# A change to a kernel

A Trainium2 kernel in raw Bass. Each change is traced through the code before it is run; then its result is given, and at the end why.

## The inputs

From the reference program:

~~~python
kernel_name = 'mk_adaln_ffn_d2_seqx_r8_21e392'
~~~

The reference program's inputs, by name, type and shape:

~~~text
x: float32 [128, 32, 512]
cond_128: float32 [128, 128]
fside_S_0: float32 [32]
L0_cond_weight: float32 [32, 8, 9]
L0_cond_c_weight: float32 [32, 128]
L0_ffn_W_base: float32 [512, 512]
L0_ffn_b_base: float32 [512]
L0_ffn_W_router: float32 [8, 512]
L0_ffn_A: float32 [8, 16, 512]
L0_ffn_B: float32 [8, 512, 16]
L1_cond_W0: float32 [128, 128]
L1_cond_b0: float32 [128]
L1_cond_W1: float32 [128, 128]
L1_cond_b1: float32 [128]
L1_cond_W2: float32 [128, 8]
L1_cond_b2: float32 [8]
L1_cond_weight: float32 [8, 32, 32, 1]
L1_cond_bias_k: float32 [8, 32]
L1_ffn_W_base: float32 [512, 512]
L1_ffn_b_base: float32 [512]
L1_ffn_W_router: float32 [8, 512]
L1_ffn_A: float32 [8, 16, 512]
L1_ffn_B: float32 [8, 512, 16]
~~~

## The kernel

This version passes the check below. Parts that the changes do not touch are left out, as marked.

~~~python
import numpy as np
import concourse.bass as bass
from concourse import mybir
from contextlib import ExitStack
F32 = mybir.dt.float32
F32R = mybir.dt.float32r
U32 = mybir.dt.uint32
ALU = mybir.AluOpType
ACT = mybir.ActivationFunctionType
AX = mybir.AxisListType
P = 128
N, C, D = 128, 32, 512
SPT = P // C
TILES = N // SPT
TAPS, GROUPS = 9, 4
PH = 16
NB = D // PH
CG = C // GROUPS
REACH = PH // 2
PAIRS = GROUPS // 2
XCOLS = GROUPS + PAIRS
QUART = 4
KT = D // P
assert NB * SPT == P and CG * PH == P and PH == QUART * KT
E, R = 8, 16
ER = E * R
AR = ER + E
SCALING = 2.0
LORA = SCALING / 2
ATT = 2 * N + 2 * E
FIRST_KS, LAST_KS = slice(0, 2), slice(2, 4)
HI, LO = 0, 1
DH = D // 2
OUT = slice(AR, AR + DH)
SPLITS = [(HI, HI), (HI, LO), (LO, HI)]
LAST = TILES - 1
LOOP_FROM = 3
UNROLL = 3
MOVES = QUART * SPT
POOL_MOVES = [(1, 0), (1, 1), (1, 2), (1, 3), (3, 1)]
ROUNDS = (TILES - 2 - LOOP_FROM) // UNROLL
assert LOOP_FROM + ROUNDS * UNROLL == TILES - 2
LINKS = [4, 5]
IOTA = slice(AR + DH, AR + DH + 2 * E)
EQUAL = slice(IOTA.stop, IOTA.stop + 2 * E)
WEIGHED = slice(EQUAL.stop, EQUAL.stop + 2 * E)
PACK = {"condT": N, "cw": C, "W0": P, "W1": P, "W2": E, "side": C, "b0": 1, "b1": 1,
        "b2": E, "ident": P, "iota": E, "own": SPT * E}
def build(nc, d):
    ctx = ExitStack()
    with ctx:
        def sb(name, shape, dt=F32):
            return ctx.enter_context(nc.sbuf_tensor(name, shape, dt))
        def bank(name):
            return ctx.enter_context(nc.psum_tensor(name, [P, 512], F32))
        def sem(name):
            return ctx.enter_context(nc.semaphore(name))
        conv_w = sb("conv_w", [P, XCOLS, P])
        wa_raw = [sb(f"wa_raw{y}", [P, KT, AR + DH]) for y in range(2)]
        wb_raw = [sb(f"wb_raw{y}", [P, KT, DH]) for y in range(2)]
        lb_raw = [sb(f"lb_raw{y}", [P, D]) for y in range(2)]
# ... lines 62 to 65 left out
        pack = sb("pack", [P, sum(PACK.values())])
# ... lines 67 to 69 left out
        some_cond = sb("some_cond", [P, 4, P])
# ... lines 71 to 84 left out
        x_first = sb("x_first", [P, XCOLS, P])
        x_raw = sb("x_raw", [P, XCOLS, P])
# ... lines 87 to 89 left out
        y0 = sb("y0", [P, D])
        y_first = sb("y_first", [P, KT, P])
        y_raw = sb("y_raw", [P, D])
# ... lines 93 to 109 left out
        ps_conv, ps_t0 = bank("ps_conv"), bank("ps_t0")
        ps_mix = ctx.enter_context(nc.psum_tensor("ps_mix", [P, 2, 512], F32))
        ps_out = [ctx.enter_context(nc.psum_tensor(f"ps_out{y}", [P, 2, 512], F32)) for y in range(2)]
# ... lines 113 to 115 left out
        l_wa, l_wb, l_lb, l_bias = ([sem(f"l_{n}{y}") for y in range(2)] for n in ("wa", "wb", "lb", "bias"))
        l_conv, l_pack, l_kern = sem("l_conv"), sem("l_pack"), sem("l_kern")
        bias_stored, l_bias_conv = sem("bias_stored"), sem("l_bias_conv")
        y_stored, y_loaded = sem("y_stored"), sem("y_loaded")
        x_loaded, tok_loaded, stored = sem("x_loaded"), sem("tok_loaded"), sem("stored")
# ... lines 121 to 124 left out
        cond_ready, cond_more, cb_mm, cb_ready = sem("cond_ready"), sem("cond_more"), sem("cb_mm"), sem("cb_ready")
        x_first_loaded, pool_moved = sem("x_first_loaded"), sem("pool_moved")
# ... lines 127 to 130 left out
        mix_first = sem("mix_first")
        names = ["xb", "conv", "y0", "x1", "x1b", "mix", "passed", "bb", "out"]
        s = {n: sem("s_" + n) for n in names}
        iota_ready = [sem("iota_ready0"), sem("iota_ready1")]
        for n in ["ar", "top", "half", "wts", "hw", "hwt", "hwh", "hwl", "yh", "yl", "base", "b", "route"]:
            s[n] = [sem(f"s_{n}{y}") for y in range(2)]
        last_half, bias_added = sem("last_half"), sem("bias_added")
        def need(eng, semaphore, value):
            if isinstance(value, int) and value <= 0:
                return
            eng.wait_ge(semaphore, value)
        def stages(eng, step, last_step=None):
            def at(t):
                (step if t < LAST - 1 else last_step or step)(t, lambda k: 0 <= t + k < TILES)
            for t in range(2, LOOP_FROM):
                at(t)
            with eng.Fori(0, ROUNDS) as i:
                t = i * UNROLL + LOOP_FROM
                for j in range(UNROLL):
                    step(t + j, lambda k: True)
            at(LAST - 1)
        def turned(y, t):
            return ps_hwT[1] if isinstance(t, int) and t in (0, LAST) else ps_hwT[y]
        def out_banks(y, t):
            return ps_out[0] if isinstance(t, int) and t == LAST else ps_out[y]
        def features(y, t, part):
            return yT[0][part] if isinstance(t, int) and t == LAST else yT[y][part]
        def by_sample(t):
            return y_raw[:, :].rearrange("p (n k c) -> p n k c", n=SPT, c=C)
        def by_part(part):
            return yT[0][part][:, :, :].rearrange("p k (n c) -> p n k c", c=C)
        def first_move(q, n):
            return (y_first[q * NB:(q + 1) * NB, :, n * C:(n + 1) * C],
                    y0_first[n * NB:(n + 1) * NB, q * P:(q + 1) * P].rearrange("p (k c) -> p k c", c=C))
        def mixed():
            return ps_mix[:, 0, :].rearrange("p (k t) -> p k t", t=P)
        def mixing(t):
            return mix[:, bass.ds(t * SPT, SPT), :].rearrange("p a b -> p (a b)")
        def mixing_half(q):
            return mix_nat[:, q * 512:(q + 1) * 512], (ps_mix[:, 0, :], ps_out[1][:, 1, :])[q]
        block = ctx.enter_context(nc.Block())
        @block.sync
        def _(sp):
            def load_x(t):
                need(sp, s["conv"], t)
                sp.dma_start(x_raw[:, :, :], d["x_phase"][t]).then_inc(x_loaded, 16)
            def store_y(t):
                sp.wait_ge(s["y0"], t + 1)
                sp.dma_start(d["y_scratch"][t].rearrange("q p x -> p q x"),
                             y0[:, :].rearrange("p (q x) -> p q x", q=QUART)).then_inc(y_stored, 16)
            def load_y(t):
                sp.wait_ge(y_stored, t * 16)
                sp.dma_start(y_raw[:, :], d["y_scratch"][t].rearrange("q (b n) x -> (q b) (n x)", n=SPT)
                             ).then_inc(y_loaded, 16)
            def load_weights(y):
                sp.dma_start(wa_raw[y][:, :, :], d[f"wa{y}"]).then_inc(l_wa[y], 16)
                sp.dma_start(wb_raw[y][:, :, :], d[f"wb{y}"]).then_inc(l_wb[y], 16)
            def load_tok(t):
                need(sp, s["xb"], t)
                sp.dma_start(x_tok[:, :], d["x_tok"][t]).then_inc(tok_loaded, 16)
            sp.dma_start(conv_w[:, :, :], d["conv_w"]).then_inc(l_conv, 16)
            sp.dma_start(x_first[:, :, :], d["x_phase"][0]).then_inc(x_first_loaded, 16)
            sp.dma_start(pack[:, :], d["pack"]).then_inc(l_pack, 16)
            sp.dma_start(x_raw[:, :, :], d["x_phase"][1]).then_inc(x_loaded, 16)
            load_weights(0)
            sp.dma_start(lb_raw[0][:, :], d["lb0"]).then_inc(l_lb[0], 16)
            sp.dma_start(kern_sb[:, :], d["kern"]).then_inc(l_kern, 16)
            sp.dma_start(bk_sb[:, :], d["bk"]).then_inc(l_kern, 16)
            load_tok(0)
            sp.dma_start(bias[0][:, :], d["bias0"]).then_inc(l_bias[0], 16)
            sp.dma_start(wa_raw[1][:, :, :], d["wa1"]).then_inc(l_wa[1], 16)
            sp.dma_start(lb_raw[1][:, :], d["lb1"]).then_inc(l_lb[1], 16)
            sp.dma_start(bias[1][:, :], d["bias1"]).then_inc(l_bias[1], 16)
            load_x(2)
            store_y(1)
            sp.dma_start(wb_raw[1][:, :, :], d["wb1"]).then_inc(l_wb[1], 16)
            load_tok(1)
            load_y(1)
            sp.wait_ge(cb_ready, 3)
            sp.dma_start(d["bias_scratch"], some_bias[:, 3, :]).then_inc(bias_stored, 16)
            sp.wait_ge(mix_zero, 1)
            sp.wait_ge(mix_nat_ready, 2)
            for n in range(SPT):
                sp.dma_start(mix[n * C:(n + 1) * C, n, :],
                             mix_nat[n:n + 1, :].rearrange("p (i o) -> p i o", o=C)).then_inc(mix_first, 16)
            sp.wait_ge(bias_stored, 16)
            def load_conv_bias(n):
                sp.dma_start(conv_bias[n::SPT, :, :],
                             d["bias_scratch"][n * TILES:(n + 1) * TILES, :].unsqueeze(0).to_broadcast([NB, TILES, C])
                             ).then_inc(l_bias_conv, 16)
            load_conv_bias(0)
            load_conv_bias(1)
            load_x(3)
            store_y(2)
            load_conv_bias(2)
            load_conv_bias(3)
            sp.dma_start(d["scratch"], mix_nat[:, :]).then_inc(mix_stored, 16)
            load_y(2)
            sp.wait_ge(mix_stored, 16)
            for j in range(SPT):
                sp.dma_start(mix[j * C:(j + 1) * C, SPT + j::SPT, :],
                             d["scratch"][SPT + j::SPT, :].rearrange("t (i o) -> i t o", o=C)).then_inc(mix_loaded, 16)
            def store(t, result=res):
                sp.wait_ge(s["out"], t + 1)
                sp.dma_start(d["out"][t], result[:, :]).then_inc(stored, 16)
            def step(t, has):
                if has(2):
                    load_x(t + 2)
                load_tok(t + 1)
                if has(-2):
                    store(t - 2)
                if has(2):
                    store_y(t + 2)
                    load_y(t + 2)
            load_tok(2)
            store_y(3)
            load_y(3)
            stages(sp, step)
            store(LAST - 2)
            store(LAST - 1)
            for half in range(2):
                sp.wait_ge(s["out"], LAST + 1 + half)
                sp.dma_start(d["out"][LAST][:, half * DH:(half + 1) * DH],
                             res_last[:, half * DH:(half + 1) * DH]).then_inc(stored, 16)
            sp.wait_ge(stored, 16 * (TILES + 1))
        @block.tensor
        def _(pe):
            mm = nc.tensor.matmul
            def conv(t):
                first = isinstance(t, int) and t == 0
                if first:
                    pe.wait_ge(l_conv, 16)
                x = x_first if first else x_raw
                need(pe, s["y0"], t)
                if first:
                    pe.wait_ge(x_first_loaded, 16)
                else:
                    pe.wait_ge(x_loaded, 16 * t)
                for g in range(GROUPS):
                    mm(ps_conv[:, g * P:(g + 1) * P], x[:, g, :], conv_w[:, g, :], start=(g == 0), stop=False,
                       skip_group_check=True)
                for pair in range(PAIRS):
                    out = ps_conv[:, 2 * pair * P:2 * (pair + 1) * P].rearrange("p (g x) -> p g x", g=2)
                    last = mm(out[:, :, P // 2:], x[:, GROUPS + pair, :],
                              conv_w[:, GROUPS + pair, :].rearrange("p (g x) -> p g x", g=2),
                              start=False, stop=True, skip_group_check=True)
                last.then_inc(s["conv"], 1)
            def first_product_0(before_last):
                pe.wait_ge(l_wa[0], 16)
                pe.wait_ge(moved, MOVES - len(POOL_MOVES))
                pe.wait_ge(pool_moved, len(POOL_MOVES))
                for k in range(KT):
                    if k == KT - 1:
                        before_last()
                    last = mm(ps_out[0][:, 0, 0:AR + DH], y_first[:, k, :], wa_raw[0][:, k, :],
                              start=(k == 0), stop=(k == KT - 1), skip_group_check=True)
                last.then_inc(s["ar"][0], 1)
            def second_product_0():
                pe.wait_ge(l_wb[0], 16)
                for k in range(KT):
                    last = mm(ps_out[0][:, 1, OUT], y_first[:, k, :], wb_raw[0][:, k, :],
                              start=(k == 0), stop=False, skip_group_check=True)
                last.then_inc(s["base"][0], 1)
            def first_product(y, t, before_low=None):
                opens = isinstance(t, int) and t == 1 - y
                if opens:
                    pe.wait_ge(wa_hi[y], 2)
                    if y == 1:
                        pe.wait_ge(mix_nat_ready, 2)
                if not (y == 1 and isinstance(t, int) and t == LAST):
                    need(pe, s["x1"] if y == 0 else s["out"], t)
                pe.wait_ge(s["yh"][y], t + y)
                for n, (dp, wp) in enumerate(SPLITS):
                    if wp == LO and opens:
                        pe.wait_ge(wa_lo[y], 2)
                    if dp == LO:
                        if before_low:
                            before_low()
                        pe.wait_ge(s["yl"][y], t + y)
                    for k in range(KT):
                        last = mm(out_banks(y, t)[:, 0, 0:AR + DH], features(y, t, dp)[:, k, :], wa[y][:, wp, k, :],
                                  start=(n == 0 and k == 0), stop=(n == len(SPLITS) - 1 and k == KT - 1),
                                  skip_group_check=True)
                last.then_inc(s["ar"][y], 1)
            def second_product(y, t, before_low=None):
                if isinstance(t, int) and t == 1 - y:
                    pe.wait_ge(wb_hi[y], 1)
                    pe.wait_ge(wb_lo[y], 1)
                for n, (dp, wp) in enumerate(SPLITS):
                    if dp == LO and before_low:
                        before_low()
                    for k in range(KT):
                        last = mm(out_banks(y, t)[:, 1, OUT], features(y, t, dp)[:, k, :], wb[y][:, wp, k, :],
                                  start=(n == 0 and k == 0), stop=False, skip_group_check=True)
                last.then_inc(s["base"][y], 1)
            def turn_hw(y, t):
                pe.wait_ge(s["hw"][y], t + 1)
                if y == 1 and isinstance(t, int) and t == 0:
                    pe.wait_ge(sums_ready, 2)
                mm(turned(y, t), hw[y][:, :], ident, is_transpose=True,
                   start=(y == 1 or isinstance(t, int) and t in (0, LAST)), stop=True,
                   skip_group_check=True).then_inc(s["hwt"][y], 1)
            def b_product(y, t):
                if isinstance(t, int) and t == 0:
                    pe.wait_ge(lb_hi[y], 1)
                    pe.wait_ge(lb_lo[y], 1)
                pe.wait_ge(s["hwh"][y], t + 1)
                for half in range(2):
                    for n, (dp, wp) in enumerate(SPLITS):
                        if half == 0 and dp == LO:
                            pe.wait_ge(s["hwl"][y], t + 1)
                        last = mm(out_banks(y, t)[:, half, OUT], hwT[y][dp][:, :],
                                  lb_w[y][:, wp, half * DH:(half + 1) * DH],
                                  start=False, stop=(n == len(SPLITS) - 1), skip_group_check=True)
                    if half == 0 and y == 1 and isinstance(t, int) and t == LAST:
                        last.then_inc(last_half, 1)
                last.then_inc(s["b"][y], 1)
            def mix_product(t):
                need(pe, s["yl"][1], t)
                pe.wait_ge(s["x1"], t + 1)
                if isinstance(t, int) and t < 2:
                    pe.wait_ge(mix_first if t == 0 else mix_loaded, 16 * SPT)
                for k in range(KT):
                    last = mm(ps_mix[:, 0, k * P:(k + 1) * P], x1[:, k * P:(k + 1) * P], mixing(t), start=True, stop=True)
                last.then_inc(s["mix"], 1)
            def keep_busy(count):
                pe.wait_ge(zeros_ready, 1)
                for _ in range(count):
                    mm(ps_out[0][:, 0, :], zeros[:, 0:P], zeros[:, :], start=True, stop=True)
            def biases_product(n, cond):
                return mm(ps_t0[:, (n + 4) * C:(n + 5) * C], cond, cw_sb, start=True, stop=True)
            keep_busy(9)
            conv(0)
            pe.wait_ge(l_pack, 16)
            mm(ps_mix[:, 1, 0:N], w0_sb, condT, start=True, stop=True).then_inc(mlp_mm, 1)
            pe.wait_ge(cond_ready, 1)
            biases_product(0, some_cond[:, 0, :]).then_inc(cb_mm, 1)
            pe.wait_ge(mlp_act, 1)
            mm(ps_mix[:, 1, N:2 * N], w1_sb, hid[:, 0, :], start=True, stop=True).then_inc(mlp_mm, 1)
            def kernel_scores():
                pe.wait_ge(mlp_act, 2)
                mm(ps_mix[:, 1, 2 * N:2 * N + E], hid[:, 1, :], w2_sb, start=True, stop=True).then_inc(mlp_mm, 1)
            def turn_probabilities():
                pe.wait_ge(mlp_dve, 9)
                nc.tensor.transpose(ps_mix[0:SPT * E, 1, 0:N], att_m[:, :, :].rearrange("p a b -> p (a b)"),
                                    ident).then_inc(mlp_mm, 1)
            def mixing_setup():
                pe.wait_ge(mlp_dve, 10)
                pe.wait_ge(l_kern, 32)
                mm(ps_mix[:, 1, N:2 * N], bk_sb[:, :], att_mT[:, :], start=True, stop=True).then_inc(mlp_mm, 1)
                biases_product(3, some_cond[:, 3, :]).then_inc(cb_mm, 1)
                for q in range(2):
                    mm(mixing_half(q)[1], att_mT[:, :], kern_sb[:, q * 512:(q + 1) * 512],
                       start=True, stop=True).then_inc(mixk_mm, 1)
            def column_sums_product():
                pe.wait_ge(ones_ready, 1)
                pe.wait_ge(k_summed, 3)
                pe.wait_ge(mixb_ready, 1)
                mm(ps_t0[:, 0:AR + DH], ones[:, :], k_sum[:, 0:AR + DH], start=True, stop=True)
                mm(ps_mix[:, 1, 0:DH], ones[:, :], k_sum[:, AR + DH:AR + D], start=True, stop=True).then_inc(sums_mm, 1)
            def step(t, has):
                first_product(0, t)
                mix_product(t - 1)
                if has(-2):
                    turn_hw(1, t - 2)
                second_product(0, t)
                if has(-2):
                    b_product(1, t - 2)
                if has(2):
                    conv(t + 2)
                first_product(1, t - 1, before_low=lambda: turn_hw(0, t))
                b_product(0, t)
                second_product(1, t - 1)
            kernel_scores()
            conv(1)
            pe.wait_ge(cond_more, 3)
            for n in range(1, 3):
                biases_product(n, some_cond[:, n, :]).then_inc(cb_mm, 1)
            first_product_0(before_last=turn_probabilities)
            mixing_setup()
            pe.wait_ge(cb_ready, 3)
            turn_hw(0, 0)
            second_product_0()
            b_product(0, 0)
            conv(2)
            first_product(0, 1)
            mix_product(0)
            second_product(0, 1)
            conv(3)
            column_sums_product()
            first_product(1, 0, before_low=lambda: turn_hw(0, 1))
            b_product(0, 1)
            second_product(1, 0)
            def last_step(t, has):
                first_product(0, t)
                turn_hw(1, t - 2)
                mix_product(t - 1)
                b_product(1, t - 2)
                second_product(0, t)
                first_product(1, t - 1, before_low=lambda: turn_hw(0, t))
                b_product(0, t)
                second_product(1, t - 1)
# ... lines 433 to 448 left out
        def _(act):
            def copy(dst, src):
                return nc.scalar.activation(dst, src, ACT.Copy)
            def move_first(q, n):
                dst, src = first_move(q, n)
                copy(dst, src).then_inc(moved, 1)
            def high_wa_part(y, ks):
                act.wait_ge(l_wa[y], 16)
                copy(wa[y][:, HI, ks, :], wa_raw[y][:, ks, :]).then_inc(wa_hi[y], 1)
            def high_wb(y):
                act.wait_ge(l_wb[y], 16)
                copy(wb[y][:, HI, :, :], wb_raw[y][:, :, :]).then_inc(wb_hi[y], 1)
            def high_lb(y):
                act.wait_ge(l_lb[y], 16)
                nc.scalar.activation(lb_w[y][:, HI, :], lb_raw[y][:, :], ACT.Copy, scale=LORA).then_inc(lb_hi[y], 1)
            def probabilities():
                act.wait_ge(mlp_dve, 3)
                nc.scalar.activation(att[:, 2, :], att[:, 1, :], ACT.Tanh).then_inc(mlp_act, 1)
            def weigh(y, t):
                act.wait_ge(s["top"][y], t + 1)
                nc.scalar.activation(half_top[y][:, :], top[y][:, 0:2], ACT.Copy, scale=0.5).then_inc(s["half"][y], 1)
                act.wait_ge(s["half"][y], t + 1)
                for k in range(2):
                    nc.scalar.activation(wts[y][:, k:k + 1], top[y][:, 1 - k:2 - k], ACT.Tanh, scale=-0.5,
                                         bias=half_top[y][:, k:k + 1]).then_inc(s["wts"][y], 1)
            def high_y(t):
                act.wait_ge(y_loaded, t * 16)
                if not (isinstance(t, int) and t == 1):
                    act.wait_ge(s["base"][0], t)
                copy(by_part(HI), by_sample(t)).then_inc(s["yh"][0], 1)
            def save_sums():
                act.wait_ge(sums_mm, 1)
                copy(column_sums[:, 0:AR + DH], ps_t0[:, 0:AR + DH]).then_inc(sums_ready, 1)
                copy(column_sums[:, AR + DH:AR + D], ps_mix[:, 1, 0:DH]).then_inc(sums_ready, 1)
            def pass_bias(t):
                if isinstance(t, int) and t == 0:
                    act.wait_ge(sums_ready, 2)
                    act.wait_ge(mixb_ready, 1)
                if isinstance(t, int) and t == 1:
                    act.wait_ge(s["x1b"], 1)
                else:
                    need(act, s["bb"], t)
                nc.scalar.activation(passed[:, :], column_sums[:, AR:AR + D], ACT.Copy,
                                     scale=mix_bias[:, bass.ds(t, 1)]).then_inc(s["passed"], 1)
            def turned_hw(y, t):
                act.wait_ge(s["hwt"][y], t + 1)
                need(act, s["b"][y], t)
                copy(hwT[y][HI][:, :], turned(y, t)).then_inc(s["hwh"][y], 1)
            def turned1(t):
                act.wait_ge(s["mix"], t + 1)
                if isinstance(t, int) and t == LAST:
                    act.wait_ge(s["base"][0], LAST + 1)
                else:
                    need(act, s["base"][1], t)
                copy(features(1, t, HI)[:, :, :], mixed()).then_inc(s["yh"][1], 1)
            def step(t, has):
                if has(-2):
                    turned_hw(1, t - 2)
                turned1(t - 1)
                weigh(0, t)
                high_y(t + 1)
                turned_hw(0, t)
                weigh(1, t - 1)
                pass_bias(t)
            nc.scalar.preload_act_table(ACT.Gelu)
            act.wait_ge(l_pack, 16)
            act.wait_ge(mlp_mm, 1)
            nc.scalar.activation(hid[:, 0, :], ps_mix[:, 1, 0:N], ACT.Gelu, bias=b0_sb).then_inc(mlp_act, 1)
            act.wait_ge(mlp_mm, 2)
            nc.scalar.activation(hid[:, 1, :], ps_mix[:, 1, N:2 * N], ACT.Gelu, bias=b1_sb).then_inc(mlp_act, 1)
            act.wait_ge(y0_half, 1)
            for n in range(SPT):
                move_first(0, n)
            act.wait_ge(s["y0"], 1)
            move_first(3, 0)
            high_wa_part(0, FIRST_KS)
            probabilities()
            high_wa_part(0, LAST_KS)
            high_wb(0)
            high_lb(0)
            weigh(0, 0)
            for q in range(2):
                act.wait_ge(mixk_mm, q + 1)
                copy(*mixing_half(q)).then_inc(mix_nat_ready, 1)
            turned_hw(0, 0)
            high_y(1)
            high_wa_part(1, FIRST_KS)
            high_wa_part(1, LAST_KS)
            high_wb(1)
            turned1(0)
            weigh(0, 1)
            save_sums()
            pass_bias(0)
            turned_hw(0, 1)
            high_lb(1)
            weigh(1, 0)
            high_y(2)
            pass_bias(1)
            stages(act, step)
            turned_hw(1, LAST - 2)
            weigh(0, LAST)
            turned1(LAST - 1)
            turned_hw(0, LAST)
            pass_bias(LAST)
            weigh(1, LAST - 1)
            turned1(LAST)
            turned_hw(1, LAST - 1)
            weigh(1, LAST)
            turned_hw(1, LAST)
        @block.vector
        def _(dve):
            v = nc.vector
            def low(dst, src, hi):
                return v.tensor_tensor(dst, src, hi, ALU.subtract)
            def low_wa_part(y, ks, n):
                dve.wait_ge(wa_hi[y], n)
                low(wa[y][:, LO, ks, :], wa_raw[y][:, ks, :], wa[y][:, HI, ks, :].bitcast(F32)).then_inc(wa_lo[y], 1)
            def low_wb(y):
                dve.wait_ge(wb_hi[y], 1)
                low(wb[y][:, LO, :, :], wb_raw[y][:, :, :], wb[y][:, HI, :, :].bitcast(F32)).then_inc(wb_lo[y], 1)
            def low_lb(y):
                dve.wait_ge(lb_hi[y], 1)
                v.scalar_tensor_tensor(out=lb_w[y][:, LO, :], in0=lb_raw[y][:, :], scalar=LORA,
                                       in1=lb_w[y][:, HI, :].bitcast(F32), op0=ALU.mult,
                                       op1=ALU.subtract).then_inc(lb_lo[y], 1)
            v.memset(zeros[:, :].bitcast(F32), 0.0).then_inc(zeros_ready, 1)
            dve.wait_ge(l_pack, 16)
            v.tensor_copy(some_cond[:, 0, :].rearrange("p (n b) -> p n b", b=NB),
                          condT[:, 0:SPT].unsqueeze(2).to_broadcast([P, SPT, NB])).then_inc(cond_ready, 1)
            def biases(first, count):
                dve.wait_ge(cb_mm, first + count)
                v.tensor_tensor(some_bias[:, first:first + count, :],
                                ps_t0[:, (first + 4) * C:(first + count + 4) * C].rearrange("p (a c) -> p a c", c=C),
                                side_sb.unsqueeze(1).to_broadcast([P, count, C]), ALU.add).then_inc(cb_ready, 1)
            biases(0, 1)
            def scores():
                dve.wait_ge(mlp_mm, 3)
                v.tensor_tensor(att[:, 0, :], ps_mix[:, 1, 2 * N:2 * N + E], b2_sb, ALU.add).then_inc(mlp_dve, 1)
                dve.wait_ge(mlp_dve, 1)
                v.tensor_reduce(att_s[:, 0:1], att[:, 0, :], AX.X, ALU.max).then_inc(mlp_dve, 1)
                dve.wait_ge(mlp_dve, 2)
                v.tensor_scalar(att[:, 1, :], att[:, 0, :], att_s[:, 0:1], 0.5, ALU.subtract,
                                ALU.mult).then_inc(mlp_dve, 1)
            def probabilities():
                dve.wait_ge(mlp_act, 3)
                v.tensor_scalar(att[:, 1, :], att[:, 2, :], -1.0, 1.0, ALU.mult, ALU.add).then_inc(mlp_dve, 1)
                dve.wait_ge(mlp_dve, 4)
                v.reciprocal(att[:, 3, :], att[:, 1, :]).then_inc(mlp_dve, 1)
                dve.wait_ge(mlp_dve, 5)
                v.tensor_scalar(att[:, 0, :], att[:, 3, :], 2.0, -1.0, ALU.mult, ALU.add).then_inc(mlp_dve, 1)
                dve.wait_ge(mlp_dve, 6)
                v.tensor_reduce(att_s[:, 1:2], att[:, 0, :], AX.X, ALU.add).then_inc(mlp_dve, 1)
                dve.wait_ge(mlp_dve, 7)
                v.reciprocal(att_s[:, 2:3], att_s[:, 1:2]).then_inc(mlp_dve, 1)
                dve.wait_ge(mlp_dve, 8)
                v.scalar_tensor_tensor(out=att_m[:, :, :], in0=att[:, 0:1, :].to_broadcast([P, SPT, E]),
                                       scalar=att_s[:, 2:3], in1=own.rearrange("p (j e) -> p j e", e=E), op0=ALU.mult,
                                       op1=ALU.mult).then_inc(mlp_dve, 1)
            def turned_probabilities():
                dve.wait_ge(mlp_mm, 4)
                v.tensor_copy(att_mT[:, :], ps_mix[0:SPT * E, 1, 0:N]).then_inc(mlp_dve, 1)
            def mixing_biases():
                dve.wait_ge(mlp_mm, 5)
                v.tensor_reduce(mix_bias[:, :], ps_mix[:, 1, N:2 * N].rearrange("p (t j) -> p t j", j=SPT),
                                AX.X, ALU.add).then_inc(mixb_ready, 1)
            def pairs(y, t, columns):
                return out_banks(y, t)[:, 0, columns].rearrange("p (k e) -> p k e", e=E)
            def done(y, t, n):
                dve.wait_ge(s["route"][y], t * LINKS[y] + n)
            def held():
                v.memset(mark[:, :], 0.0)
            def add_mixing_bias(t, out, columns):
                return v.scalar_tensor_tensor(out=out[:, 0, columns], in0=column_sums[:, columns],
                                              scalar=mix_bias[:, bass.ds(t, 1)], in1=out[:, 0, columns],
                                              op0=ALU.mult, op1=ALU.add)
            def choose(y, t):
                def link(instruction):
                    instruction.then_inc(s["route"][y], 1)
                out = out_banks(y, t)
                logits = out[:, 0, ER:AR]
                if isinstance(t, int) and t == 0:
                    dve.wait_ge(s["ar"][y], 1)
                    if y == 1:
                        dve.wait_ge(sums_ready, 1)
                    v.tensor_copy(pairs(y, t, IOTA), iota.unsqueeze(1).to_broadcast([P, 2, E])).then_inc(iota_ready[y], 1)
                dve.wait_ge(s["ar"][y], t + 1)
                if y == 1:
                    columns = slice(ER, AR) if isinstance(t, int) and t == LAST else slice(0, AR)
                    link(add_mixing_bias(t, out, columns))
                    done(y, t, 1)
                held()
                v.max(top[y][:, :], logits).then_inc(s["top"][y], 1)
                dve.wait_ge(s["top"][y], t + 1)
                held()
                link(v.max_index(top_i[y][:, :], top[y][:, :], logits))
                done(y, t, y + 1)
                link(v.tensor_tensor(pairs(y, t, EQUAL), pairs(y, t, IOTA),
                                     top_i[y][:, 0:2].unsqueeze(2).to_broadcast([P, 2, E]), ALU.is_equal))
            def gate(y, t):
                def link(instruction):
                    instruction.then_inc(s["route"][y], 1)
                done(y, t, y + 2)
                dve.wait_ge(s["wts"][y], (t + 1) * 2)
                link(v.scalar_tensor_tensor(out=pairs(y, t, WEIGHED), in0=wts[y][:, :].unsqueeze(2).to_broadcast([P, 2, E]),
                                            scalar=1.0, in1=pairs(y, t, EQUAL), op0=ALU.add, op1=ALU.mult))
                done(y, t, y + 3)
                link(v.tensor_reduce(gates[y][:, :], pairs(y, t, WEIGHED).rearrange("p k e -> p e k"), AX.X, ALU.add))
                done(y, t, y + 4)
                v.tensor_tensor(hw[y][:, :].rearrange("p (e r) -> p e r", e=E),
                                out_banks(y, t)[:, 0, 0:ER].rearrange("p (e r) -> p e r", e=E),
                                gates[y][:, :].unsqueeze(2).to_broadcast([P, E, R]),
                                ALU.mult).then_inc(s["hw"][y], 1)
            def turned_hw(y, t):
                dve.wait_ge(s["hwh"][y], t + 1)
                low(hwT[y][LO][:, :], turned(y, t), hwT[y][HI][:, :].bitcast(F32)).then_inc(s["hwl"][y], 1)
            def halves(features):
                return features[:, :].rearrange("p (h d) -> p h d", h=2)
            def result(t, residual=x1b):
                dve.wait_ge(s["b"][1], t + 1)
                dve.wait_ge(s["x1b"], t + 1)
                need(dve, stored, t * 16)
                v.tensor_tensor(halves(res), ps_out[1][:, :, OUT], halves(residual), ALU.add).then_inc(s["out"], 1)
            def last_result():
                dve.wait_ge(s["x1b"], LAST + 1)
                for half in range(2):
                    if half == 0:
                        dve.wait_ge(last_half, 1)
                    else:
                        dve.wait_ge(s["b"][1], LAST + 1)
                    v.tensor_tensor(halves(res_last)[:, half, :], out_banks(1, LAST)[:, half, OUT],
                                    halves(base_bias)[:, half, :], ALU.add).then_inc(s["out"], 1)
            def middle(t):
                dve.wait_ge(s["b"][0], t + 1)
                dve.wait_ge(s["xb"], t + 1)
                need(dve, s["mix"], t)
                if isinstance(t, int) and t == 1:
                    dve.wait_ge(s["bb"], 1)
                else:
                    need(dve, s["x1b"], t)
                v.tensor_tensor(halves(x1), ps_out[0][:, :, OUT], halves(xb), ALU.add).then_inc(s["x1"], 1)
            def with_bias(dst, quarters, the_bias):
                parts = slice(quarters.start * KT, quarters.stop * KT)
                return v.tensor_tensor(
                    dst[:, :].rearrange("p (o g c) -> p o g c", g=GROUPS, c=CG)[:, parts],
                    ps_conv[:, :].rearrange("p (g o c) -> p o g c", g=GROUPS, c=CG)[:, parts],
                    the_bias.rearrange("p (g c) -> p g c", c=CG).unsqueeze(1)
                    .to_broadcast([P, parts.stop - parts.start, GROUPS, CG]), ALU.add)
            def first_conv_out():
                dve.wait_ge(s["conv"], 1)
                dve.wait_ge(cb_ready, 1)
                with_bias(y0_first, slice(0, 2), some_bias[:, 0, :]).then_inc(y0_half, 1)
                with_bias(y0_first, slice(2, 4), some_bias[:, 0, :]).then_inc(s["y0"], 1)
            def move_first(q, n):
                dst, src = first_move(q, n)
                v.tensor_copy(dst, src).then_inc(moved, 1)
            def conv_out(t):
                dve.wait_ge(s["conv"], t + 1)
                need(dve, y_stored, (t - 1) * 16)
                need(dve, s["yl"][0], t - 1)
                if isinstance(t, int) and t < 3:
                    dve.wait_ge(cb_ready, 2)
                    the_bias = some_bias[:, t, :]
                else:
                    if isinstance(t, int) and t == 3:
                        dve.wait_ge(l_bias_conv, 16 * SPT)
                    the_bias = conv_bias[:, bass.ds(t, 1), :].rearrange("p a c -> p (a c)")
                with_bias(y0, slice(0, QUART), the_bias).then_inc(s["y0"], 1)
            def turned1(t):
                dve.wait_ge(s["yh"][1], t + 1)
                low(features(1, t, LO)[:, :, :], mixed(), features(1, t, HI)[:, :, :].bitcast(F32)).then_inc(s["yl"][1], 1)
            def step(t, has):
                choose(0, t)
                if has(-2):
                    turned_hw(1, t - 2)
                turned1(t - 1)
                if has(-2):
                    result(t - 2)
                gate(0, t)
                if has(2):
                    conv_out(t + 2)
                turned_hw(0, t)
                choose(1, t - 1)
                middle(t)
                gate(1, t - 1)
            first_conv_out()
            dve.wait_ge(s["y0"], 1)
            for n in range(SPT):
                move_first(2, n)
            move_first(3, 2)
            move_first(3, 3)
            scores()
            biases(1, 2)
            conv_out(1)
            probabilities()
            turned_probabilities()
            choose(0, 0)
            biases(3, 1)
            low_lb(0)
            gate(0, 0)
            low_wa_part(0, FIRST_KS, 1)
            turned_hw(0, 0)
            low_wa_part(0, LAST_KS, 2)
            mixing_biases()
            low_wb(0)
            middle(0)
            conv_out(2)
            low_wa_part(1, FIRST_KS, 1)
            choose(0, 1)
            turned1(0)
            gate(0, 1)
            low_wa_part(1, LAST_KS, 2)
            low_wb(1)
            turned_hw(0, 1)
            choose(1, 0)
            middle(1)
            conv_out(3)
            low_lb(1)
            gate(1, 0)
            stages(dve, step)
            choose(0, LAST)
            turned_hw(1, LAST - 2)
            gate(0, LAST)
            turned1(LAST - 1)
            turned_hw(0, LAST)
            result(LAST - 2)
            middle(LAST)
            choose(1, LAST - 1)
            turned1(LAST)
            gate(1, LAST - 1)
            turned_hw(1, LAST - 1)
            choose(1, LAST)
            add_mixing_bias(LAST, out_banks(1, LAST), slice(0, ER)).then_inc(bias_added, 1)
            dve.wait_ge(bias_added, 1)
            gate(1, LAST)
            result(LAST - 1, x1b_last)
            turned_hw(1, LAST)
            last_result()
        @block.gpsimd
        def _(pool):
            g = nc.gpsimd
            def low_y(t):
                pool.wait_ge(s["yh"][0], t)
                g.tensor_tensor(by_part(LO), by_sample(t), by_part(HI).bitcast(F32),
                                ALU.subtract).then_inc(s["yl"][0], 1)
            def form_xb(t):
                pool.wait_ge(tok_loaded, 16 * (t + 1))
                need(pool, s["x1"], t)
                g.tensor_tensor(xb[:, :], x_tok[:, :], bias[0][:, :], ALU.add).then_inc(s["xb"], 1)
            def form_base_bias(t):
                pool.wait_ge(s["passed"], t + 1)
                need(pool, s["x1b"], t)
                g.tensor_tensor(base_bias[:, :], passed[:, :], bias[1][:, :], ALU.add).then_inc(s["bb"], 1)
            def form_x1b(t, dst=x1b):
                if dst is x1b:
                    need(pool, s["out"], t)
                pool.wait_ge(s["x1"], t + 1)
                pool.wait_ge(s["bb"], t + 1)
                g.tensor_tensor(dst[:, :], x1[:, :], base_bias[:, :], ALU.add).then_inc(s["x1b"], 1)
            def step(t, has):
                form_base_bias(t - 1)
                form_xb(t)
                low_y(t + 1)
                form_x1b(t - 1)
            g.memset(mix[:, :, :], 0.0).then_inc(mix_zero, 1)
            g.memset(ones[:, :], 1.0).then_inc(ones_ready, 1)
            pool.wait_ge(l_pack, 16)
            g.tensor_copy(some_cond[:, 3, :].rearrange("p (n t) -> p n t", t=TILES),
                          condT.rearrange("p (t n) -> p n t", n=SPT)).then_inc(cond_more, 1)
            for t in range(1, 3):
                g.tensor_copy(some_cond[:, t, :].rearrange("p (b n) -> p b n", b=NB),
                              condT[:, t * SPT:(t + 1) * SPT].unsqueeze(1).to_broadcast([P, NB, SPT])
                              ).then_inc(cond_more, 1)
            pool.wait_ge(cond_more, 3)
            pool.wait_ge(y0_half, 1)
            for n, (q, sample) in enumerate(POOL_MOVES):
                need(pool, pool_moved, n)
                if q > 1:
                    pool.wait_ge(s["y0"], 1)
                dst, src = first_move(q, sample)
                g.tensor_copy(dst, src).then_inc(pool_moved, 1)
# ... lines 829 to 832 left out
            low_y(1)
            pool.wait_ge(l_wa[1], 16)
            g.tensor_tensor(k_sums[:, :, 0:AR + DH], wa_raw[1][:, 0:2, :], wa_raw[1][:, 2:4, :],
                            ALU.add).then_inc(k_summed, 1)
            pool.wait_ge(l_wb[1], 16)
            g.tensor_tensor(k_sums[:, :, AR + DH:AR + D], wb_raw[1][:, 0:2, :], wb_raw[1][:, 2:4, :],
                            ALU.add).then_inc(k_summed, 1)
# ... lines 840 to 855 left out
def kernel(**inputs):
# ... lines 857 to 884 left out
    kern = np.tile(wk.transpose(0, 2, 1).reshape(E, C * C), (SPT, 1))
# ... lines 886 to 888 left out
    def weights(layer, order):
        wb, a, r, b = (i[f"L{layer}_ffn_{n}"] for n in ("W_base", "A", "W_router", "B"))
        return {
            f"wa{layer}": order(np.concatenate([a.reshape(ER, D).T, r.T, wb.T[:, :DH]], axis=1)),
            f"wb{layer}": order(wb.T[:, DH:]),
            f"lb{layer}": b.transpose(0, 2, 1).reshape(ER, D),
            f"bias{layer}": np.tile(i[f"L{layer}_ffn_b_base"], (P, 1)),
        }
    f = np.float32
    pack = {
# ... lines 899 to 901 left out
        "side": np.tile(i["fside_S_0"], (P, 1)),
        "b0": i["L1_cond_b0"][:, None], "b1": i["L1_cond_b1"][:, None],
        "b2": np.tile(i["L1_cond_b2"], (P, 1)),
        "ident": np.eye(P, dtype=f),
        "iota": np.tile(np.arange(E, dtype=f), (P, 1)),
        "own": np.repeat(np.tile(np.eye(SPT, dtype=f), (P // SPT, 1)), E, axis=1),
# ... lines 908 to 920 left out
    d = {k: nc.dram_tensor(f"in_{k}", a.shape, F32, kind="ExternalInput").ap() for k, a in arrays.items()}
    d["out"] = nc.dram_tensor("out", (TILES, P, D), F32, kind="ExternalOutput").ap()
    d["scratch"] = nc.dram_tensor("scratch", (N, C * C), F32, kind="Internal").ap()
    d["y_scratch"] = nc.dram_tensor("y_scratch", (TILES, QUART, P, P), F32, kind="Internal").ap()
    d["bias_scratch"] = nc.dram_tensor("bias_scratch", (N, C), F32, kind="Internal").ap()
# ... lines 926 to 929 left out
~~~

## The check

Each version is built for the chip and then run in the instruction-level simulator with its race detector on. The run must end, and the outputs must be finite and agree with the reference within bounds. A version can fail by a data race, a semaphore race, a deadlock, NaN or inf, wrong values, a read of memory that it has not written, or a refusal by the build. The simulator fills memory that was never written with NaN and refuses most reads of bytes that still belong to an earlier tile.

## Change 1, to the kernel above

~~~diff
--- before.py
+++ after.py
@@ -162,6 +162,12 @@
         def first_move(q, n):
             return (y_first[q * NB:(q + 1) * NB, :, n * C:(n + 1) * C],
                     y0_first[n * NB:(n + 1) * NB, q * P:(q + 1) * P].rearrange("p (k c) -> p k c", c=C))
+        def put_y(eng, t):
+            return eng.dma_start(d["y_scratch"][t].rearrange("q p x -> p q x"),
+                                 y0[:, :].rearrange("p (q x) -> p q x", q=QUART)).then_inc(y_stored, 16)
+        def get_y(eng, t):
+            return eng.dma_start(y_raw[:, :], d["y_scratch"][t].rearrange("q (b n) x -> (q b) (n x)", n=SPT)
+                                 ).then_inc(y_loaded, 16)
         def mixed():
             return ps_mix[:, 0, :].rearrange("p (k t) -> p k t", t=P)
         def mixing(t):
@@ -176,36 +182,36 @@
                 sp.dma_start(x_raw[:, :, :], d["x_phase"][t]).then_inc(x_loaded, 16)
             def store_y(t):
                 sp.wait_ge(s["y0"], t + 1)
-                sp.dma_start(d["y_scratch"][t].rearrange("q p x -> p q x"),
-                             y0[:, :].rearrange("p (q x) -> p q x", q=QUART)).then_inc(y_stored, 16)
+                put_y(sp, t)
             def load_y(t):
                 sp.wait_ge(y_stored, t * 16)
-                sp.dma_start(y_raw[:, :], d["y_scratch"][t].rearrange("q (b n) x -> (q b) (n x)", n=SPT)
-                             ).then_inc(y_loaded, 16)
+                get_y(sp, t)
             def load_weights(y):
                 sp.dma_start(wa_raw[y][:, :, :], d[f"wa{y}"]).then_inc(l_wa[y], 16)
                 sp.dma_start(wb_raw[y][:, :, :], d[f"wb{y}"]).then_inc(l_wb[y], 16)
             def load_tok(t):
                 need(sp, s["xb"], t)
                 sp.dma_start(x_tok[:, :], d["x_tok"][t]).then_inc(tok_loaded, 16)
+            sp.dma_start(pack[:, :], d["pack"]).then_inc(l_pack, 16)
             sp.dma_start(conv_w[:, :, :], d["conv_w"]).then_inc(l_conv, 16)
             sp.dma_start(x_first[:, :, :], d["x_phase"][0]).then_inc(x_first_loaded, 16)
-            sp.dma_start(pack[:, :], d["pack"]).then_inc(l_pack, 16)
             sp.dma_start(x_raw[:, :, :], d["x_phase"][1]).then_inc(x_loaded, 16)
-            load_weights(0)
-            sp.dma_start(lb_raw[0][:, :], d["lb0"]).then_inc(l_lb[0], 16)
+            sp.dma_start(wa_raw[0][:, :, :], d["wa0"]).then_inc(l_wa[0], 16)
             sp.dma_start(kern_sb[:, :], d["kern"]).then_inc(l_kern, 16)
             sp.dma_start(bk_sb[:, :], d["bk"]).then_inc(l_kern, 16)
+            sp.dma_start(wb_raw[0][:, :, :], d["wb0"]).then_inc(l_wb[0], 16)
+            sp.dma_start(lb_raw[0][:, :], d["lb0"]).then_inc(l_lb[0], 16)
             load_tok(0)
             sp.dma_start(bias[0][:, :], d["bias0"]).then_inc(l_bias[0], 16)
             sp.dma_start(wa_raw[1][:, :, :], d["wa1"]).then_inc(l_wa[1], 16)
+            sp.wait_ge(s["conv"], 1)
+            sp.wait_ge(x_first_loaded, 16)
+            sp.dma_start(x_first[:, :, :], d["x_phase"][3]).then_inc(x_first_loaded, 16)
             sp.dma_start(lb_raw[1][:, :], d["lb1"]).then_inc(l_lb[1], 16)
+            load_x(2)
             sp.dma_start(bias[1][:, :], d["bias1"]).then_inc(l_bias[1], 16)
-            load_x(2)
-            store_y(1)
             sp.dma_start(wb_raw[1][:, :, :], d["wb1"]).then_inc(l_wb[1], 16)
             load_tok(1)
-            load_y(1)
             sp.wait_ge(cb_ready, 3)
             sp.dma_start(d["bias_scratch"], some_bias[:, 3, :]).then_inc(bias_stored, 16)
             sp.wait_ge(mix_zero, 1)
@@ -220,10 +226,11 @@
                              ).then_inc(l_bias_conv, 16)
             load_conv_bias(0)
             load_conv_bias(1)
-            load_x(3)
             store_y(2)
             load_conv_bias(2)
             load_conv_bias(3)
+            sp.wait_ge(s["conv"], 3)
+            sp.dma_start(x_raw[:, :, :], d["x_phase"][4]).then_inc(x_loaded, 16)
             sp.dma_start(d["scratch"], mix_nat[:, :]).then_inc(mix_stored, 16)
             load_y(2)
             sp.wait_ge(mix_stored, 16)
@@ -234,7 +241,7 @@
                 sp.wait_ge(s["out"], t + 1)
                 sp.dma_start(d["out"][t], result[:, :]).then_inc(stored, 16)
             def step(t, has):
-                if has(2):
+                if has(2) and not (isinstance(t, int) and t == 2):
                     load_x(t + 2)
                 load_tok(t + 1)
                 if has(-2):
@@ -257,15 +264,15 @@
         def _(pe):
             mm = nc.tensor.matmul
             def conv(t):
-                first = isinstance(t, int) and t == 0
-                if first:
+                if isinstance(t, int) and t == 0:
                     pe.wait_ge(l_conv, 16)
-                x = x_first if first else x_raw
                 need(pe, s["y0"], t)
-                if first:
-                    pe.wait_ge(x_first_loaded, 16)
+                if isinstance(t, int) and t in (0, 3):
+                    x = x_first
+                    pe.wait_ge(x_first_loaded, 16 if t == 0 else 32)
                 else:
-                    pe.wait_ge(x_loaded, 16 * t)
+                    x = x_raw
+                    pe.wait_ge(x_loaded, 16 * t if isinstance(t, int) and t < 3 else 16 * (t - 1))
                 for g in range(GROUPS):
                     mm(ps_conv[:, g * P:(g + 1) * P], x[:, g, :], conv_w[:, g, :], start=(g == 0), stop=False,
                        skip_group_check=True)
@@ -275,13 +282,11 @@
                               conv_w[:, GROUPS + pair, :].rearrange("p (g x) -> p g x", g=2),
                               start=False, stop=True, skip_group_check=True)
                 last.then_inc(s["conv"], 1)
-            def first_product_0(before_last):
+            def first_product_0():
                 pe.wait_ge(l_wa[0], 16)
                 pe.wait_ge(moved, MOVES - len(POOL_MOVES))
                 pe.wait_ge(pool_moved, len(POOL_MOVES))
                 for k in range(KT):
-                    if k == KT - 1:
-                        before_last()
                     last = mm(ps_out[0][:, 0, 0:AR + DH], y_first[:, k, :], wa_raw[0][:, k, :],
                               start=(k == 0), stop=(k == KT - 1), skip_group_check=True)
                 last.then_inc(s["ar"][0], 1)
@@ -359,14 +364,15 @@
                     mm(ps_out[0][:, 0, :], zeros[:, 0:P], zeros[:, :], start=True, stop=True)
             def biases_product(n, cond):
                 return mm(ps_t0[:, (n + 4) * C:(n + 5) * C], cond, cw_sb, start=True, stop=True)
-            keep_busy(9)
-            conv(0)
+            keep_busy(6)
             pe.wait_ge(l_pack, 16)
             mm(ps_mix[:, 1, 0:N], w0_sb, condT, start=True, stop=True).then_inc(mlp_mm, 1)
             pe.wait_ge(cond_ready, 1)
             biases_product(0, some_cond[:, 0, :]).then_inc(cb_mm, 1)
+            keep_busy(1)
             pe.wait_ge(mlp_act, 1)
             mm(ps_mix[:, 1, N:2 * N], w1_sb, hid[:, 0, :], start=True, stop=True).then_inc(mlp_mm, 1)
+            keep_busy(1)
             def kernel_scores():
                 pe.wait_ge(mlp_act, 2)
                 mm(ps_mix[:, 1, 2 * N:2 * N + E], hid[:, 1, :], w2_sb, start=True, stop=True).then_inc(mlp_mm, 1)
@@ -402,11 +408,13 @@
                 b_product(0, t)
                 second_product(1, t - 1)
             kernel_scores()
-            conv(1)
+            conv(0)
+            turn_probabilities()
             pe.wait_ge(cond_more, 3)
             for n in range(1, 3):
                 biases_product(n, some_cond[:, n, :]).then_inc(cb_mm, 1)
-            first_product_0(before_last=turn_probabilities)
+            conv(1)
+            first_product_0()
             mixing_setup()
             pe.wait_ge(cb_ready, 3)
             turn_hw(0, 0)
@@ -516,17 +524,21 @@
             nc.scalar.activation(hid[:, 0, :], ps_mix[:, 1, 0:N], ACT.Gelu, bias=b0_sb).then_inc(mlp_act, 1)
             act.wait_ge(mlp_mm, 2)
             nc.scalar.activation(hid[:, 1, :], ps_mix[:, 1, N:2 * N], ACT.Gelu, bias=b1_sb).then_inc(mlp_act, 1)
+            probabilities()
             act.wait_ge(y0_half, 1)
             for n in range(SPT):
                 move_first(0, n)
             act.wait_ge(s["y0"], 1)
             move_first(3, 0)
             high_wa_part(0, FIRST_KS)
-            probabilities()
+            act.wait_ge(s["y0"], 2)
+            put_y(nc.scalar, 1)
             high_wa_part(0, LAST_KS)
+            high_lb(0)
             high_wb(0)
-            high_lb(0)
             weigh(0, 0)
+            act.wait_ge(y_stored, 16)
+            get_y(nc.scalar, 1)
             for q in range(2):
                 act.wait_ge(mixk_mm, q + 1)
                 copy(*mixing_half(q)).then_inc(mix_nat_ready, 1)
@@ -540,9 +552,9 @@
             save_sums()
             pass_bias(0)
             turned_hw(0, 1)
+            high_y(2)
+            weigh(1, 0)
             high_lb(1)
-            weigh(1, 0)
-            high_y(2)
             pass_bias(1)
             stages(act, step)
             turned_hw(1, LAST - 2)
@@ -580,7 +592,6 @@
                 v.tensor_tensor(some_bias[:, first:first + count, :],
                                 ps_t0[:, (first + 4) * C:(first + count + 4) * C].rearrange("p (a c) -> p a c", c=C),
                                 side_sb.unsqueeze(1).to_broadcast([P, count, C]), ALU.add).then_inc(cb_ready, 1)
-            biases(0, 1)
             def scores():
                 dve.wait_ge(mlp_mm, 3)
                 v.tensor_tensor(att[:, 0, :], ps_mix[:, 1, 2 * N:2 * N + E], b2_sb, ALU.add).then_inc(mlp_dve, 1)
@@ -730,22 +741,23 @@
                 choose(1, t - 1)
                 middle(t)
                 gate(1, t - 1)
+            biases(0, 1)
+            scores()
+            probabilities()
             first_conv_out()
+            turned_probabilities()
             dve.wait_ge(s["y0"], 1)
             for n in range(SPT):
                 move_first(2, n)
             move_first(3, 2)
             move_first(3, 3)
-            scores()
             biases(1, 2)
             conv_out(1)
-            probabilities()
-            turned_probabilities()
+            low_wa_part(0, FIRST_KS, 1)
             choose(0, 0)
             biases(3, 1)
             low_lb(0)
             gate(0, 0)
-            low_wa_part(0, FIRST_KS, 1)
             turned_hw(0, 0)
             low_wa_part(0, LAST_KS, 2)
             mixing_biases()
@@ -761,9 +773,9 @@
             turned_hw(0, 1)
             choose(1, 0)
             middle(1)
+            gate(1, 0)
             conv_out(3)
             low_lb(1)
-            gate(1, 0)
             stages(dve, step)
             choose(0, LAST)
             turned_hw(1, LAST - 2)
~~~

### Trace

1. The hunks, in order.
- Helpers `put_y`, `get_y`: the old store and load on any engine; `y0`, `y_scratch`, `y_raw`, `y_stored`, `y_loaded`.
- SP prologue: loads reordered; `x_first` reloaded with `x_phase[3]`; `store_y(1)`, `load_y(1)` leave SP.
- SP: `load_x(3)` removed; `x_phase[4]` into `x_raw` behind `s["conv"] >= 3`.
- SP `step`: no `load_x` at t = 2.
- PE `conv`: t in (0, 3) reads `x_first`; new `x_loaded` counts.
- `first_product_0` loses `before_last`.
- PE prologue: `keep_busy` split 6, 1, 1 on `ps_out[0]` bank 0; `conv(0)` later.
- PE: `conv(0)`, `turn_probabilities()`, bias products, `conv(1)`; `ps_mix[:, 1]`, `ps_t0`.
- ACT: `probabilities()` earlier; `put_y`, `get_y` of tile 1; `high_lb(0)` before `high_wb(0)`.
- ACT: `high_y(2)`, `weigh(1, 0)`, `high_lb(1)` reordered.
- DVE: `biases(0, 1)` moved; `scores`, `probabilities`, `turned_probabilities`, `low_wa_part(0, FIRST_KS, 1)` earlier.
- DVE: `gate(1, 0)` before `conv_out(3)`.

2. `x_loaded` counts. Loads: `x_phase[1]` gives 16, `[2]` 32, `[4]` 48, `[5]` 64. `conv(1)` needs 16, `conv(2)` 32, `conv(4)` 16·3 = 48, `conv(5)` 64. With `has(2)` true up to t = 29, `conv(31)` needs 480; loads are 1, 2, 4 to 31, 30 in all, 480. The counts agree. The load of `x_phase[4]` overwrites `x_raw` after `s["conv"] >= 3`, so after `conv(2)` read it. `load_x(5)` needs `s["conv"] >= 5`, so `conv(4)` has read; each load is issued after the previous one was consumed.

3. `x_first`. The reload follows `sp.wait_ge(s["conv"], 1)` and `sp.wait_ge(x_first_loaded, 16)`; `conv(3)` needs 32. The PE wait on 16 precedes `conv(0)`, hence the second increment. Both directions are ordered.

4. Does the new prologue close a cycle? PE matmuls raise `mlp_mm` to 3, DVE `scores` raises `mlp_dve` to 3, ACT `probabilities` raises `mlp_act` to 3, DVE reaches 9, PE runs `conv(0)` and the transpose (4), DVE runs `first_conv_out` and `turned_probabilities` (10). The moves need `y0_half` and `s["y0"] >= 1`, both given. `conv_out(1)` needs `s["conv"] >= 2` and `cb_ready >= 2`; `conv(1)` precedes `first_product_0`, so ACT's `act.wait_ge(s["y0"], 2)` is met. `weigh(0, 0)` follows `choose(0, 0)`, and `low_lb(0)` needs `high_lb(0)`, issued before it. SP's `s["conv"] >= 3` needs `conv(2)`, behind `b_product(0, 0)`, which needs nothing later on SP. `gate(1, 0)` needs `weigh(1, 0)`, behind `high_y(2)`, which needs `load_y(2)`, needing `conv_out(2)` and `mix_nat_ready`, both earlier. PE's `first_product(0, 2)` in the first step needs `middle(1)` and `high_y(2)`; `conv(4)` needs `conv_out(3)`, now after `gate(1, 0)`, which is reachable. No cycle appears.

5. PSUM banks. `ps_mix[:, 1]`: the transpose follows `mlp_dve >= 9`, after `scores` read the bank; `mixing_setup` follows `mlp_dve >= 10`. `ps_t0`: `biases(0, 1)` reads it, and bias products 1 and 2 write the same bank. They follow `turn_probabilities`, whose `mlp_dve >= 9` comes from DVE instructions after `biases(0, 1)`; DVE `first_conv_out` also holds `cb_ready >= 1`, though PE sees that only later. The Trainium skill, "PSUM — Partial Sum Buffer", states that the VectorE queue is strict FIFO. Bias product 3 follows `first_product_0`; `biases(1, 2)` is issued after DVE's moves, and no PE wait covers it: `mlp_dve >= 10` now comes from `turned_probabilities`, which stands before `biases(1, 2)`. In the earlier version `turned_probabilities` came after `biases(1, 2)`, so that wait closed the pair. Does another line close it? PE before `biases_product(3, ...)` waits on `l_wa[0]`, `moved >= 11`, `pool_moved >= 5`, `mlp_dve >= 10`, `l_kern`. `moved` counts ACT's five moves and DVE's six, issued on DVE before `biases(1, 2)` and on ACT before `act.wait_ge(s["y0"], 2)`. `conv(1)` needs only `s["y0"] >= 1`. So the write of columns 224 to 255 of `ps_t0` and the DVE read of columns 160 to 223 are unordered: different bytes, one bank, all four quadrants. The same page states that a TensorE write and a VectorE read on one bank and quadrant collide even on disjoint columns. This is a bank conflict that nothing orders.

6. `y_raw`, first trips. `get_y(nc.scalar, 1)` follows `act.wait_ge(y_stored, 16)` and is the first write. `load_y(2)` on SP needs `y_stored >= 32`, so `store_y(2)`, so `conv_out(2)`, which needs `s["yl"][0] >= 1` from `low_y(1)`, after `high_y(1)`. Readers of tile 1 finish before the overwrite. `y0`: `conv_out(2)` holds `y_stored >= 16`, after ACT's store read it.

7. `y_stored` and `y_loaded` now have two issuing engines. The second store is ordered after `conv_out(2)`'s wait on 16; ACT's wait on 16 precedes `get_y`, `high_y(1)`, `low_y(1)` and so `conv_out(2)`. The increments stay in sequence, and `y_loaded` follows the same chain. A scalar-queue DMA without cast is a legal plain copy.

8. `wa_hi[0]`: `low_wa_part(0, FIRST_KS, 1)` needs 1; both increments come from ACT in order, and 1 means the first part. The second increment now follows `s["y0"] >= 2` only; either value implies the first copy. `l_kern` waits on the full 32.

9. `keep_busy(1)` writes `ps_out[0]` bank 0 before any reader; `first_product_0` opens with `start=(k == 0)`. `high_y(2)` still holds `s["base"][0] >= 2`, and the HI tile's GpSimd reader `low_y(1)` precedes `y_loaded >= 32`. `low_lb(1)` follows `high_lb(1)`, and `b_product(1, 0)` waits on both. `conv_out(3)` needs `l_bias_conv >= 64`, issued before SP's new wait. The last PE lines, part of the GpSimd prologue and the host code are left out (partly left out: kernel).

10. Weighing. Counts, cycles and the y and x buffers close. The one open pair is bias product 3 against `biases(1, 2)` on `ps_t0`: the line that ordered them, `pe.wait_ge(mlp_dve, 10)`, lost that meaning when `turned_probabilities()` moved ahead. In time the DVE read likely runs during the four `first_product_0` matmuls, so a true overlap is not certain, yet no semaphore orders the pair. The forecast is a data race, reported as a PSUM bank conflict on `ps_t0`.

Verdict before the run: it fails with a data race (chance of passing: 17 in 100).

### Result

The version failed with a data race.

~~~text
PsumBankConflict: PSUM bank conflict (core 0): PE WRITE(ps_t0) and the earlier DVE READ(ps_t0) both use PSUM bank 1, partitions 0-31, and nothing orders them: the earlier instruction is DVE instruction #22 and engine PE is only synchronized with DVE instructions through #21.
Prior Instruction I-1326 : DVE TensorTensor wait:S[cb_mm]>=3 out=[dt.float32@some_bias_set+32:[[128, 128], [1, 64]]] in=[dt.float32@ps_t0_set+160:[[512, 128], [1, 64]], dt.float32@pack_set+424:[[634, 128], [0, 2], [1, 32]]] op=AluOpType.add  update:S[cb_ready]++1
Current Instruction I-279 :  PE Matmult out=[dt.float32@ps_t0_set+224:[[512, 128], [1, 32]]] in=[dt.float32@pack_set+128:[[634, 128], [1, 32]], dt.float32@some_cond_set+384:[[512, 128], [1, 128]]] start_tensor_calc=True stop_tensor_calc=True tile_size=(128, 128) tile_position=(0, 0)  update:S[cb_mm]++1
~~~

## Trying a fix

Step 5 found it: PE's write at `ps_t0` column 224 is bias product 3; DVE #22, reading from column 160, is `biases(1, 2)`, beyond the #21 PE knows. PE must wait for that read's increment, `cb_ready >= 2`, directly before product 3; the DVE order stays.

~~~diff
--- before.py
+++ after.py
@@ -385,4 +385,5 @@
                 pe.wait_ge(l_kern, 32)
                 mm(ps_mix[:, 1, N:2 * N], bk_sb[:, :], att_mT[:, :], start=True, stop=True).then_inc(mlp_mm, 1)
+                pe.wait_ge(cb_ready, 2)
                 biases_product(3, some_cond[:, 3, :]).then_inc(cb_mm, 1)
                 for q in range(2):
~~~

The second `cb_ready` increment comes from `biases(1, 2)` itself, so its read ends before the write. That instruction needs only `cb_mm >= 3`, which PE supplies earlier, so no cycle arises; the third increment needs product 3 and follows the wait. The later `cb_ready >= 3` still holds. The remaining risk is a second fault that this early stop hid, in the reordered prologue or where left-out lines place `ps_hwT[0]`. Chance of passing: 85 in 100.

The patched version passed the check.

The run confirms that no race, deadlock or wrong value is left in the simulator; the patched version was not run on a chip. The wait cures the fault by ordering this pair. It orders more than the pair: the two mixing products behind bias product 3 in PE's queue now wait for `biases(1, 2)` too. Placing wait and product after their loop would avoid that, untested. The try's worry about `ps_hwT[0]` rested on left-out lines.

## Why change 1 failed

The deciding rule is the one that step 5 takes from the Trainium skill, "PSUM — Partial Sum Buffer": two engines on one bank and quadrant must be ordered, even on disjoint columns. Before the change both `pe.wait_ge(mlp_dve, 9)` in `turn_probabilities` and `pe.wait_ge(mlp_dve, 10)` protected the lines, because `probabilities()` and `turned_probabilities()` stood after `biases(1, 2)` on DVE. The change moved both ahead of it. On a chip, accesses that overlap in time raise `PSUM_COLLISION` and mostly give the reader wrong data; whether these two overlap there is not run.

The trace in hindsight. Step 5 decided it, and its finding holds.

Two side statements are false. Step 5: "`conv(1)` needs only `s["y0"] >= 1`"; it also waits for `x_loaded >= 16`. Step 8: the second increment "follows `s["y0"] >= 2` only"; `high_wa_part` also waits for `l_wa[0] >= 16`. Neither wait involves DVE, so the finding stands. Step 10 is also wrong to call `pe.wait_ge(mlp_dve, 10)` "the line that ordered them": before the change the wait for 9, which PE meets earlier, already ordered them.

The failing run settles that no semaphore orders the pair. Step 10's timing, "likely runs during the four `first_product_0` matmuls", is a guess that no run measured. Steps 6 and 7 pass through `low_y(1)`, which follows left-out GpSimd lines; the patched version's pass showed no fault there.

To carry over. When an instruction that increments a semaphore moves earlier in its engine's stream, list the instructions it jumps over and check whether another engine's wait on that count was their only ordering. For PSUM, compare two engines' accesses by bank and quadrant, not by column.
